# A change to a kernel

A Trainium2 kernel in raw Bass. Each change is traced through the code before it is run; then its result is given, and at the end why.

## The inputs

The reference program's inputs, by name, type and shape:

~~~text
x: float32 [2, 1024, 256]
ctx_1024: float32 [2, 64, 256]
mask_BxS2_bf1: bool [2, 64]
mask_SxS2_bk1: bool [1024, 64]
mask_BxSxS2_ik1: int32 [2, 1024, 64]
g_xattn: float32 [4]
g_ffn: float32 [4]
L0_xattn_Wq: float32 [256, 256]
L0_xattn_bq: float32 [256]
L0_xattn_Wk: float32 [256, 256]
L0_xattn_bk: float32 [256]
L0_xattn_Wv: float32 [256, 256]
L0_xattn_bv: float32 [256]
L0_xattn_Wo: float32 [256, 256]
L0_xattn_bo: float32 [256]
L0_xattn_gamma: float32 [256]
L0_xattn_beta: float32 [256]
L0_ffn_Wr: float32 [256, 8]
L0_ffn_br: float32 [8]
L0_ffn_W1: float32 [8, 256, 1024]
L0_ffn_b1: float32 [8, 1024]
L0_ffn_W2: float32 [8, 1024, 256]
L0_ffn_b2: float32 [8, 256]
L1_xattn_Wq: float32 [256, 256]
L1_xattn_bq: float32 [256]
L1_xattn_Wk: float32 [256, 256]
L1_xattn_bk: float32 [256]
L1_xattn_Wv: float32 [256, 256]
L1_xattn_bv: float32 [256]
L1_xattn_Wo: float32 [256, 256]
L1_xattn_bo: float32 [256]
L1_ffn_Wg: float32 [8, 256, 1024]
L1_ffn_Wu: float32 [8, 256, 1024]
L1_ffn_Wd: float32 [8, 1024, 256]
L2_xattn_Wq: float32 [256, 256]
L2_xattn_Wk: float32 [256, 256]
L2_xattn_Wv: float32 [256, 256]
L2_xattn_wq_h: float32 [256, 16]
L2_xattn_bq_h: float32 [16]
L2_xattn_wk_h: float32 [256, 16]
L2_xattn_bk_h: float32 [16]
L2_xattn_wv_h: float32 [256, 16]
L2_xattn_bv_h: float32 [16]
L2_xattn_Wo: float32 [256, 256]
L2_ffn_router_w: float32 [8, 256]
L2_ffn_w1: float32 [8, 256, 1024]
L2_ffn_b1: float32 [8, 1024]
L2_ffn_w2: float32 [8, 1024, 256]
L2_ffn_b2: float32 [8, 256]
L3_xattn_wq_kernel: float32 [256, 256]
L3_xattn_wq_bias: float32 [256]
L3_xattn_wk_kernel: float32 [256, 256]
L3_xattn_wk_bias: float32 [256]
L3_xattn_wv_kernel: float32 [256, 256]
L3_xattn_wv_bias: float32 [256]
L3_xattn_wo_kernel: float32 [256, 256]
L3_xattn_wo_bias: float32 [256]
L3_ffn_gate_w: float32 [256, 8]
L3_ffn_gate_b: float32 [8]
L3_ffn_w1: float32 [8, 256, 1024]
L3_ffn_b1: float32 [8, 1024]
L3_ffn_w2: float32 [8, 1024, 256]
L3_ffn_b2: float32 [8, 256]
~~~

## The kernel

This version passes the check below. Parts that the changes do not touch are left out, as marked.

~~~python
from contextlib import ExitStack
import numpy as np
import concourse.bass as bass
from concourse import mybir
ALU = mybir.AluOpType
ACT = mybir.ActivationFunctionType
AX = mybir.AxisListType
F32 = mybir.dt.float32
F32R = mybir.dt.float32r
BF16 = mybir.dt.bfloat16
U8 = mybir.dt.uint8
I32 = mybir.dt.int32
U32 = mybir.dt.uint32
P = 128
B, SEQ, D = 2, 1024, 256
S2 = 64
T = B * SEQ
NT = T // P
TB = NT // B
KD = D // P
GROUP = 4
GT = GROUP * P
NG = NT // GROUP
H, HD = 16, 16
HC = P // HD
# ... lines 26 to 29 left out
VC = 2 * HD
# ... lines 31 to 39 left out
PAIRED = 2 * GT
# ... lines 41 to 60 left out
def build(nc, a, out, subs):
    with ExitStack() as ctx:
        def sb(name, shape, dt=F32, stack=ctx):
            return stack.enter_context(nc.sbuf_tensor(name, shape, dt))
# ... lines 65 to 68 left out
        xT = sb("xT", [P, KD, T])
# ... lines 70 to 91 left out
        ps = ctx.enter_context(nc.psum_tensor("ps", [P, 8, 512], F32))
# ... lines 93 to 121 left out
        xflat = xT[:, :, :].rearrange("p k t -> p (k t)")
# ... lines 123 to 128 left out
        with ExitStack() as attn_mem:
            def asb(name, shape, dt=F32):
                return sb(name, shape, dt, attn_mem)
            ctxD = asb("ctxD", [P, KD, B, 2, S2])
# ... lines 133 to 140 left out
            kblk = sb("kblk", [P, B, KD, HC, S2], stack=mha_mem)
            vblk = sb("vblk", [P, B, PAIRS, VC], stack=mha_mem)
            hones = sb("hones", [P, 2, HD], stack=mha_mem)
# ... lines 144 to 147 left out
            wh = sb("wh", [P, 3, KD, HD], stack=a2_mem)
            wqkv = sb("wqkv", [P, 3, KD, HD], stack=a2_mem)
            wo8 = sb("wo8", [P, D], stack=a2_mem)
            bh = sb("bh", [HD, 2], stack=a2_mem)
            bvh = sb("bvh", [P, HD], stack=a2_mem)
            khT = sb("khT", [HD, B, S2], stack=a2_mem)
            vh = sb("vh", [P, B, HD + 1], stack=a2_mem)
            qhT = sb("qhT", [HD, T], stack=a2_mem)
            oh8 = sb("oh8", [P, NT, HC, HD], stack=a2_mem)
            rs2 = sb("rs2", [P, 2, PAIRS], stack=a2_mem)
            ot8 = sb("ot8", [P, 2, P], stack=a2_mem)
        with ExitStack() as a0_mem:
# ... lines 160 to 166 left out
            kv0 = asb("kv0", [P, B, KD, D])
            ksum0 = asb("ksum0", [P, B, KD])
            nbcol0 = asb("nbcol0", [P, KD])
            q_pos = asb("q_pos", [P, 2, KD, GT])
            q_neg = asb("q_neg", [P, 2, KD, GT])
            q_den = asb("q_den", [P, 2, KD, GT])
            q_inv = asb("q_inv", [P, 2, KD, GT])
            q_o = asb("q_o", [P, KD, GT])
        xTh = sb("xTh", [P, KD, T], F32R)
        xTl = sb("xTl", [P, KD, T], F32R)
        h_act = sb("h_act", [P, 2, GT])
        logit_rows = sb("logit_rows", [P, NG, P])
        h_hi = sb("h_hi", [P, FH, GT], F32R)
        h_lo = sb("h_lo", [P, FH, GT], F32R)
# ... lines 181 to 199 left out
        tr_done, xt_done, xl_done = sem("tr_done"), sem("xt_done"), sem("xl_done")
        x_done, link_s, out_done = sem("x_done"), sem("link_s"), sem("out_done")
# ... lines 202 to 212 left out
        p_early, p_up, p_copy, p_sum, p_act, p_h, p_hi, p_lo, p_down, p_y = (
            sem(f"p_{n}") for n in ("early", "up", "copy", "sum", "act", "h", "hi", "lo", "down", "y"))
# ... lines 215 to 219 left out
        in_moe, zeroed = sem("in_moe"), sem("zeroed")
# ... lines 221 to 223 left out
        r_item, r_code, r_hot, r_tok, ln_kept = sem("r_item"), sem("r_code"), sem("r_hot"), sem("r_tok"), sem("ln_kept")
        x_tr, x_hi, x_lo, y_out, y_tr, y_copied = (
            sem(n) for n in ("x_tr", "x_hi", "x_lo", "y_out", "y_tr", "y_copied"))
        m_act, y_half = sem("m_act"), sem("y_half")
        x_in = [sem("x_in0"), sem("x_in1")]
        y_st = [sem("y_st0"), sem("y_st1")]
        fetched = [sem(f"fetched{g}") for g in range(NG)]
# ... lines 231 to 236 stand in the diff
        H_BANK = {"11": 4, "12": 4, "22": 5, "21": 3}
        def x_block(kj, tp):
            k, j = int(kj[0]) - 1, int(kj[1]) - 1
            return xT[:, k, (2 * tp + j) * GT:(2 * tp + j + 1) * GT]
        def x_operand(half, op, tp):
            o, cols = X_OPS[op], slice(tp * GT, (tp + 1) * GT)
            if o < 4:
                return (xTh, xTl)[half][:, o // 2, o % 2 * PAIRED + tp * GT:o % 2 * PAIRED + (tp + 1) * GT]
# ... lines 245 to 283 left out
        def _(sp):
# ... lines 285 to 299 left out
            def zero_outputs():
                sp.wait_ge(zeroed, 1)
                for l in (2, 3):
                    for h in range(TOPK[l]):
                        sp.dma_start(y_tok[l].rearrange("(h p c) d -> h p c d", h=TOPK[l], p=P)[h],
                                     zero_row.unsqueeze(1).to_broadcast([P, T // P, D])).then_inc(zeroed, 16)
# ... lines 306 to 335 left out
            def load_wat(n):
                if n > 0:
                    before = max(l for l in range(n) if f"attn{l}" in N)
                    sp.wait_ge(x_done, NT * (N[f"attn{before}"] + 1))
# ... lines 340 to 348 left out
            def load_vectors(layer):
                if layer == 3 and "attn1" in N:
                    sp.wait_ge(x_done, NT * (N["attn1"] + 1))
# ... lines 352 to 355 left out
                if layer == 1:
                    sp.dma_start(mask8[:, 0:B, :], a["mask_BxS2_bf1"].rearrange("(o b) s -> o b s", o=1).to_broadcast([P, B, S2])).then_inc(in_mask, 16)
# ... lines 358 to 376 left out
            def load_attn2(n):
                sp.wait_ge(p_up, 12 * 2 * UNITS)
                sp.dma_start(wh[:, :, :, :], a["attn2_heads"].rearrange("i (k p) j -> p i k j", p=P)).then_inc(in_a2, 16)
                sp.dma_start(bh[:, :], a["attn2_bias"]).then_inc(in_a2, 16)
                sp.dma_start(bvh[:, :], row(a["L2_xattn_bv_h"], HD)).then_inc(in_a2, 16)
# ... lines 382 to 412 left out
            for g in range(NG):
                sp.wait_ge(x_done, NT * (len(subs) - 1) + (g + 1) * GROUP)
# ... lines 415 to 417 left out
        def _(pool):
# ... lines 419 to 425 left out
            pool.affine_select(out=ident[:, :], in_=ident[:, :], compare_op=ALU.not_equal, fill=1.0,
                               base=0, pattern=[[-1, P]], channel_multiplier=1).then_inc(const_done, 1)
            pool.affine_select(out=hmask[:, :], in_=hmask[:, :], compare_op=ALU.is_ge, fill=0.0,
                               base=0, pattern=[[-HD, HC]], channel_multiplier=1).then_inc(const_done, 1)
            pool.wait_ge(const_done, 8)
            pool.affine_select(out=hmask[:, :], in_=hmask[:, :], compare_op=ALU.is_ge, fill=0.0,
                               base=HD - 1, pattern=[[HD, HC]], channel_multiplier=-1).then_inc(const_done, 1)
# ... lines 433 to 445 left out
            pool.affine_select(out=tri[:, :], in_=tri[:, :], compare_op=ALU.is_ge, fill=0.0,
# ... lines 447 to 454 left out
            pool.tensor_scalar(nbcol0[:, :], bcol0[:, :], -1.0, None, ALU.mult).then_inc(a0_beta, 1)
            pool.tensor_scalar(brow0[:, 3:5, :], brow0[:, 3:5, :], gates[:, 0:1], None, ALU.mult).then_inc(a0_beta, 1)
# ... lines 457 to 469 left out
            def tables(layer, m):
# ... lines 471 to 478 left out
                pool.tensor_scalar(brow[:, 2, :], brow[:, 1, :], gates[:, layer:layer + 1], None, ALU.mult).then_inc(m_bo, 1)
                pool.wait_ge(f_up, CHUNKS[name] + COUNTS[name][2])
                for r in range(2):
                    pool.tensor_copy(ctxD[:, :, :, r, :], ctxT[:, :, :].rearrange("p k (b s) -> p k b s", b=B)).then_inc(m_tab, 1)
# ... lines 483 to 500 left out
            def ffn1(n):
# ... lines 502 to 537 left out
                pool.memset(zero_row, 0.0).then_inc(zeroed, 1)
# ... lines 539 to 541 left out
            def moe(layer):
                name = f"ffn{layer}"
                nth, items, tiles, on_pool = MOE.index(layer), ITEMS[layer], IR[layer] // P, not LOW_ON_VECTOR[layer]
# ... lines 545 to 564 left out
                if layer > 0:
                    pool.wait_ge(zeroed, 1 + 16 * 3)
# ... lines 567 to 592 left out
            if "attn2" in N:
                pool.wait_ge(p_up, 12 * 2 * UNITS)
                for r in range(2):
                    pool.tensor_copy(ctxD[:, :, :, r, :], ctxT[:, :, :].rearrange("p k (b s) -> p k b s", b=B)).then_inc(a2_pool, 1)
                pool.memset(vh[:, :, HD:HD + 1], 1.0).then_inc(a2_pool, 1)
# ... lines 598 to 604 left out
        def _(pe):
# ... lines 606 to 608 left out
            def fill(bank, count):
                for _ in range(count):
                    pe.matmul(ps[:, bank, 0:2 * P], filler[:, 0:P], filler, start=True, stop=True)
            def turn_norm(n, wide=False, after=None):
                for g in range(NG):
                    pe.wait_ge(ln_done, NT * n + GROUP * (g + 1))
                    if g >= 2 and not wide:
                        pe.wait_ge(xt_done, NG * n + g - 1)
# ... lines 617 to 625 left out
            def turn_group(n, g):
                banks = TURN_BANK[n][g % 2]
                pe.wait_ge(ln_done, NT * n + GROUP * (g + 1))
                if g >= 2:
                    pe.wait_ge(xt_done, NG * n + g - 1)
# ... lines 631 to 635 left out
            def logits_group(layer, n, g):
                if g == 0:
                    pe.wait_ge(in_moe, 16 * 11)
                pe.wait_ge(xt_done, NG * n + g + 1)
                if g == 0 and n == 1:
                    pe.wait_ge(a0_res, NT)
                for k in range(KD):
                    for t in range(GROUP):
                        i = g * GROUP + t
                        last = mm(ps[t * ER:(t + 1) * ER, 5 if g % 2 == 0 else 4 if n == 1 else 6, g * P:(g + 1) * P], wr[:, layer, k, :], xT[:, k, i * P:(i + 1) * P], k == 0, k == KD - 1)
                last.then_inc(r_lt, 1)
            def logits_back(layer, n, g):
                pe.wait_ge(r_lc, NG * MOE.index(layer) + g + 1)
# ... lines 649 to 651 left out
            def logits_step(layer, n, g):
# ... lines 653 to 655 left out
                if g == NG - 1:
                    fill(3 if n == 1 else 7, 6)
# ... lines 658 to 663 left out
            fill(6, 28)
            def attn0():
                def turn(g):
                    pe.wait_ge(ln_done, GROUP * (g + 1))
                    if g >= 2:
                        pe.wait_ge(xt_done, g - 1)
# ... lines 670 to 674 left out
                def query(s):
                    pe.wait_ge(xt_done, s + 1)
                    if s > 0:
                        pe.wait_ge(a0_r, 5 * s - 1)
                    blk = slice(s * GT, (s + 1) * GT)
                    for c in range(KD):
                        for k in range(KD):
                            last = mm(ps[:, c, :], wat[:, 0, k, c * P:(c + 1) * P], xT[:, k, blk], k == 0, k == KD - 1)
                    last.then_inc(a0_q, 1)
                def numerator(s):
                    b = s * B // NG
# ... lines 686 to 701 left out
                fill(7, 8)
                pe.wait_ge(in_wat, 64)
                query(0)
# ... lines 705 to 711 left out
                fill(7, 10)
                query(1)
                pe.wait_ge(a0_k, 2)
                for b in range(B):
# ... lines 716 to 718 left out
                pe.wait_ge(xt_done, NG)
                for b in range(B):
# ... lines 721 to 726 left out
                for s in range(NG):
                    numerator(s)
                    if s + 2 < NG:
                        query(s + 2)
                    fill(7, A0_FILLS[s])
                    project(s)
                for g in range(NG):
                    if g >= 2:
                        fill(3, 20)
# ... lines 736 to 740 left out
            def mha(layer, m, n):
# ... lines 742 to 747 left out
                for b in range(B):
# ... lines 749 to 751 left out
                pe.wait_ge(x_done, NT * (n - 1) + GROUP + 2)
                fill(0, 14)
# ... lines 754 to 758 left out
                def query(i, first=False):
                    if not first:
                        pe.wait_ge(m_min, base + i)
                    for c in range(KD):
                        for k in range(KD):
                            last = mm(ps[:, 0, c * P:(c + 1) * P], wat[:, 0, k, c * P:(c + 1) * P], xT[:, k, bass.ts(i, P)], k == 0, k == KD - 1)
                    last.then_inc(m_q, 1)
                def scores(i, first=False):
                    pe.wait_ge(m_qt, 2 * (base + i + 1))
                    if not first:
                        pe.wait_ge(m_min, base + i)
                    for c in range(KD):
                        for r in range(STRIPS):
                            d = slice(r * SP_ROWS, (r + 1) * SP_ROWS)
                            last = mm(ps[:, r, D + c * P:D + (c + 1) * P], qt[d, 0, c, :],
                                      kblk[d, i // TB, c, r * SP_HEADS:(r + 1) * SP_HEADS, :], True, True)
                            if c == KD - 1:
                                last.then_inc(m_s, 1)
# ... lines 777 to 790 left out
                def output(i):
                    pe.wait_ge(m_ot, base + i + 1)
                    if n > 0 or not isinstance(i, int) or i > 0:
                        pe.wait_ge(x_done, NT * n + i)
# ... lines 795 to 797 left out
                def step(i, j, first=False, ahead=True):
                    if ahead:
                        query(i + 2)
                    else:
                        pe.wait_ge(m_min, base + NT)
                        fill(0, 6)
                    turn_probs(i, j)
                    if not ahead:
                        fill(0, 6)
                    if ahead:
                        scores(i + 2)
# ... lines 809 to 811 left out
                pe.wait_ge(xt_done, NG * n + 1)
                query(0, True)
                scores(0, True)
                fill(7, 8)
                turn_group(n, 1)
                fill(7, 6)
                turn_group(n, 2)
                turn_group(n, 3)
                query(1)
                scores(1)
                pe.wait_ge(xt_done, NG * (n + 1))
                fill(7, 10)
# ... lines 824 to 828 left out
                fill(0, 6)
                output(NT - 1)
                fill(0, 26)
            def ffn1(n):
# ... lines 833 to 855 left out
                def group(u, z, tp, first=False, fresh_x=False, fresh_next=False, end=False):
# ... lines 857 to 861 left out
                    if first:
                        pe.wait_ge(xt_done, NG * n + 3)
# ... lines 864 to 866 left out
                    if first:
                        fill(UC, 24)
# ... lines 869 to 884 left out
                    if not first:
                        pe.wait_ge(p_wdown, u + tp)
                        if fresh_x:
                            pe.wait_ge(xt_done, NG * (n + 1))
# ... lines 889 to 893 left out
                    if first:
                        pe.wait_ge(xt_done, NG * (n + 1))
                        fill(7, 40)
# ... lines 897 to 933 left out
                def back(i, bank, at):
                    for d in range(KD):
                        last = pe.transpose(ps[:, bank, at * D + d * P:at * D + (d + 1) * P], xT[:, d, i * P:(i + 1) * P], ident[:, :])
# ... lines 937 to 954 left out
                pe.wait_ge(x_done, NT * n + GROUP)
                for i in range(3 * GROUP, NT):
                    back(i, BACK[i // 2], i % 2)
            def moe(layer, n):
                name = f"ffn{layer}"
                nth, cap, items, tiles = MOE.index(layer), CAP[layer], ITEMS[layer], IR[layer] // P
                if layer:
                    turn_norm(n, after=lambda g: logits_step(layer, n, g))
                fill(7, 24 if TOPK[layer] == 1 else 42)
# ... lines 964 to 973 left out
                fill(7, {0: 44, 2: 28, 3: 42}[layer])
# ... lines 975 to 983 left out
                fill(4, 44)
# ... lines 985 to 990 left out
                def up(e, s, f, start=False):
# ... lines 992 to 998 left out
                    tok = slice(s * GT * 2, s * GT * 2 + cap)
# ... lines 1000 to 1027 left out
                def expert(e, s, start=False, end=False):
                    for f in range(FC):
# ... lines 1030 to 1032 left out
                        elif not start:
# ... lines 1034 to 1041 left out
                fill(4, 10)
# ... lines 1043 to 1059 left out
            def attn2(n):
                pe.wait_ge(in_wat, 64 * WAT[2])
                pe.wait_ge(in_a2, 48)
                for i in range(3):
                    for c in range(KD):
                        for k in range(KD):
                            last = mm(ps[:, 6, (i * KD + c) * HD:(i * KD + c + 1) * HD], wat[:, i, k, c * P:(c + 1) * P],
                                      wh[:, i, k, :], k == 0, k == KD - 1)
                last.then_inc(a2_w, 1)
                pe.wait_ge(a2_wc, 1)
                pe.wait_ge(a2_pool, 2)
                for k in range(KD):
                    mm(ps[0:HD, 7, 0:P], wqkv[:, 1, k, :], ctxT[:, k, :], k == 0, k == KD - 1)
                for b in range(B):
# ... lines 1074 to 1088 stand in the diff
                    pe.wait_ge(xt_done, NG * n + g + 1)
                    if g >= 2:
                        pe.wait_ge(a2_qc, g - 1)
                    for k in range(KD):
                        last = mm(ps[0:HD, A2_Q[g], :], wqkv[:, 0, k, :], xT[:, k, g * GT:(g + 1) * GT], k == 0, k == KD - 1)
                    last.then_inc(a2_q, 1)
                def scores(h):
                    pe.wait_ge(a2_qc, 2 * (h + 1))
                    pe.wait_ge(a2_kvb, 3)
                    for t in range(TB):
                        i = h * TB + t
                        last = mm(ps[:, A2_S[h], t * S2:(t + 1) * S2], qhT[:, i * P:(i + 1) * P], khT[:, h, :], True, True)
                    last.then_inc(a2_s, 1)
# ... lines 1102 to 1104 left out
                        i = h * TB + 2 * q
                        last = pe.transpose(ps[:, A2_PTR[h], q * P:(q + 1) * P], sc[:, 0, i:i + 2, :], ident[:, :])
                    last.then_inc(a2_ptr, 1)
                def values(h):
                    pe.wait_ge(a2_pt, h + 1)
                    for q in range(PAIRS // 2):
                        for r in range(2):
                            half = slice(r * S2, (r + 1) * S2)
# ... lines 1113 to 1125 stand in the diff
                scores(1)
                values(0)
                fill(0, 6)
                for i in range(NT + 1):
                    if i == 2:
                        turn_probs(1)
                    if i == 3:
                        values(1)
                    if i < NT:
                        pe.wait_ge(a2_oh, 2 * (i // TB + 1))
                        if i >= 2:
                            pe.wait_ge(a2_ot, i - 1)
                        pe.transpose(ps[:, A2_TR[i % 2], 0:P], oh8[:, i, :, :], ident[:, :]).then_inc(a2_tr, 1)
                    if i > 0:
                        pe.wait_ge(a2_ot, i)
                        if i > 2:
                            pe.wait_ge(x_done, NT * n + i - 2)
# ... lines 1143 to 1149 stand in the diff
                moe(2, N["ffn2"])
            if "attn3" in N:
                mha(3, 1, N["attn3"])
            if "ffn3" in N:
                moe(3, N["ffn3"])
        @block.scalar
        def _(act):
            act.wait_ge(in_gate, 32)
            act.activation(gates[:, :], gates_raw[:, :], ACT.Tanh).then_inc(gates_done, 1)
            act.wait_ge(ctx_tr, 1)
            act.activation(ctxT[:, :, :], ps[:, 7, 0:D].rearrange("p (k s) -> p k s", k=KD), ACT.Copy).then_inc(ctxT_done, 1)
            def copy_turned(n, dst, wide=False):
                for g in range(NG):
                    act.wait_ge(tr_done, NG * n + g + 1)
                    act.activation(dst[:, :, g * GT:(g + 1) * GT], ps[:, (g if wide else g % 2) * 2:(g if wide else g % 2) * 2 + 2, :],
                                   ACT.Copy).then_inc(xt_done, 1)
            act.wait_ge(const_done, 9)
            def copy_group(n, g):
                act.wait_ge(tr_done, NG * n + g + 1)
                low, high = TURN_BANK[n][g % 2]
                act.activation(xT[:, :, g * GT:(g + 1) * GT], ps[:, low:high + 1, :], ACT.Copy).then_inc(xt_done, 1)
# ... lines 1171 to 1176 left out
            def norm_rstd(n, g):
                group_rstd(norm_no(n, g), g)
# ... lines 1179 to 1182 left out
            def copy_logits(layer, n, g):
                act.wait_ge(r_lt, NG * MOE.index(layer) + g + 1)
                act.activation(logit_rows[:, g, :], ps[:, 5 if g % 2 == 0 else 4 if n == 1 else 6, g * P:(g + 1) * P], ACT.Copy).then_inc(r_lc, 1)
            def attn0():
                def copy(g):
                    act.wait_ge(tr_done, g + 1)
                    act.activation(xT[:, :, g * GT:(g + 1) * GT], ps[:, 2 + g % 2 * 2:4 + g % 2 * 2, :], ACT.Copy).then_inc(xt_done, 1)
# ... lines 1190 to 1197 left out
                def denominator(s):
                    b = s * B // NG
# ... lines 1200 to 1212 left out
                copy(0)
                group_rstd(2, 2)
                copy(1)
# ... lines 1216 to 1220 left out
                copy(2)
                copy(3)
# ... lines 1223 to 1225 left out
                for s in range(NG):
# ... lines 1227 to 1230 left out
                    if s > 0:
                        norm_rstd(1, s - 1)
# ... lines 1233 to 1238 left out
            def mha(layer, m, n):
# ... lines 1240 to 1244 left out
                def query(i):
                    act.wait_ge(m_q, base + i + 1)
                    for c in range(KD):
                        act.activation(qt[:, 0, c, :], ps[:, 0, c * P:(c + 1) * P], ACT.Identity, bias=bcol[:, c:c + 1]).then_inc(m_qt, 1)
# ... lines 1249 to 1251 left out
                def probs(i):
                    act.wait_ge(m_ptr, base + i + 1)
                    for half in range(2):
                        act.activation(pt[:, half * 4:(half + 1) * 4, :], ps[:, 4 + half, :].rearrange("p (q t) -> p q t", q=4),
                                       ACT.Copy).then_inc(m_pt, 1)
# ... lines 1257 to 1261 left out
                def step(i, j, queries=True, more=True, rstds=False, norms=None):
                    if queries:
                        query(i + 2)
# ... lines 1265 to 1267 left out
                    if rstds:
                        for g in range(NG - 1):
                            norm_rstd(n + 1, g)
# ... lines 1271 to 1273 left out
                norm_rstd(n, 0)
                norm_rstd(n, 1)
                copy_group(n, 0)
                query(0)
                norm_rstd(n, 2)
                copy_group(n, 1)
                norm_rstd(n, 3)
                copy_group(n, 2)
                copy_group(n, 3)
                query(1)
# ... lines 1284 to 1292 left out
                if soon:
                    norm_tiles(1, 6, 3 * GROUP)
                    norm_rstd(n + 1, NG - 1)
            def ffn1(n):
                act.preload_act_table(ACT.Silu)
                def copy(g):
                    act.wait_ge(tr_done, NG * n + g + 1)
                    act.activation(xT[:, :, g * GT:(g + 1) * GT], ps[:, 2 * g:2 * g + 2, :], ACT.Copy).then_inc(xt_done, 1)
                def x_high(op, tp):
# ... lines 1302 to 1304 left out
                    else:
                        act.wait_ge(xt_done, NG * n + 2 * tp + int(op[1]))
                        src = x_block(op, tp)
                    act.activation(x_operand(0, op, tp), src, ACT.Copy).then_inc(p_xhi, 1)
                def keep(G, m, i):
# ... lines 1310 to 1317 left out
                    act.activation(dst, ps[:, 3 * m + (1 if i == 2 else 2), :], ACT.Copy).then_inc(p_copy, 1)
# ... lines 1319 to 1326 left out
                def high(G, c):
                    act.wait_ge(p_h, 4 * G + CHUNK[c])
                    act.activation(h_hi[:, SLOT[c], :], ps[:, H_BANK[c], :], ACT.Copy).then_inc(p_hi, 1)
# ... lines 1330 to 1357 left out
                copy(0)
                copy(1)
                x_high("21", 0)
                x_high("T1", 0)
                copy(2)
                x_high("11", 0)
                x_high("22", 0)
                copy(3)
# ... lines 1366 to 1369 left out
                group(0, first=True, x_next=True)
                group(1)
                with act.Fori(2, 2 * UNITS - 2, 2) as G:
                    for tp in range(2):
                        group(G + tp)
                group(2 * UNITS - 2)
                group(2 * UNITS - 1, end=True)
                silu(2 * UNITS - 1, "21")
# ... lines 1378 to 1387 stand in the diff
                func = {0: ACT.Relu, 2: ACT.Gelu, 3: ACT.Relu}[layer]
                def weights_upper(u, s, q):
                    act.wait_ge(w_in[q], 16 * (LOADS[name][q] + u + 1))
                    act.activation(whi[:, s, q, :], wraw[:, q, :], ACT.Copy).then_inc(w_hi, 1)
                if layer == 0:
                    weights_upper(0, 0, 0)
                    weights_upper(0, 0, 1)
                    norm_rstd(n, NG - 1)
# ... lines 1396 to 1403 left out
                else:
                    if layer == 3:
                        for g in range(NG - 1):
                            norm_rstd(n, g)
                    weights_upper(0, 0, 0)
                    norm_rstd(n, NG - 1)
                    for q in range(1, 4):
                        weights_upper(0, 0, q)
                    for g in range(NG):
                        act.wait_ge(tr_done, NG * n + g + 1)
                        act.activation(xT[:, :, g * GT:(g + 1) * GT], ps[:, g % 2 * 2:g % 2 * 2 + 2, :], ACT.Copy).then_inc(xt_done, 1)
# ... lines 1415 to 1421 left out
                def rows_upper(e, s):
                    act.wait_ge(x_tr, EXPERTS[name] + e + 1)
                    act.activation(xTh[:, :, s * GT * 2:s * GT * 2 + cap], ps[:, 6:8, 0:cap], ACT.Copy).then_inc(x_hi, 1)
                def hidden(e, f, ex, start=False):
# ... lines 1426 to 1431 left out
                    act.activation(h_hi[:, f % 4, 0:cap], ps[:, f % 2, 0:cap], ACT.Copy).then_inc(f_hi, 1)
# ... lines 1433 to 1455 left out
                moe(0, N["ffn0"])
            if "attn1" in N:
                mha(1, 0, N["attn1"])
            if "ffn1" in N:
                ffn1(N["ffn1"])
            def attn2(n):
                def query(g):
                    act.wait_ge(a2_q, g + 1)
# ... lines 1464 to 1470 stand in the diff
                    act.activation(sc[:, 0, tiles, :], sc[:, 0, tiles, :], ACT.Exp).then_inc(a2_exp, 1)
                def probs(h):
                    act.wait_ge(a2_ptr, h + 1)
# ... lines 1474 to 1486 stand in the diff
                    if i == 1:
                        exps(1)
                    if i == 2:
                        probs(1)
                    act.wait_ge(a2_tr, i + 1)
# ... lines 1492 to 1499 stand in the diff
                moe(2, N["ffn2"])
            if "attn3" in N:
                mha(3, 1, N["attn3"])
            if "ffn3" in N:
                moe(3, N["ffn3"])
        @block.vector
        def _(dve):
# ... lines 1507 to 1517 left out
            def norm_group(n, g):
                dve.wait_ge(std_done, norm_no(n, g) + 1)
                for i in range(g * GROUP, (g + 1) * GROUP):
                    dve.tensor_scalar(lnx[:, i, :], xs[:, i, :], mv[:, i, 0:1], st_rstd[:, i:i + 1],
                                      ALU.subtract, ALU.mult).then_inc(ln_done, 1)
            def norm(n):
                for g in range(NG):
                    norm_group(n, g)
            def shift(n, g):
                four = slice(g * GROUP, (g + 1) * GROUP)
                dve.wait_ge(std_done, norm_no(n, g) + 1)
                dve.scalar_tensor_tensor(out=nmr[:, four], in0=mv[:, four, 0], scalar=-1.0, in1=st_rstd[:, four],
                                         op0=ALU.mult, op1=ALU.mult).then_inc(nmr_done, 1)
            def next_stats(n, i):
                if n + 1 < len(subs):
                    dve.wait_ge(x_done, NT * n + i + 1)
                    dve.bn_stats(bn[:, i, :], xs[:, i, :]).then_inc(bn_done, 1)
            def attn0():
                def first_norm(g):
                    dve.wait_ge(std_done, g + 1)
                    for i in range(g * GROUP, (g + 1) * GROUP):
                        dve.tensor_scalar(lnx[:, i, :], xs[:, i, :], mv[:, i, 0:1], st_rstd[:, i:i + 1],
                                          ALU.subtract, ALU.mult).then_inc(ln_done, 1)
# ... lines 1541 to 1543 left out
                def quotient(s):
                    dve.wait_ge(a0_den, 4 * (s + 1))
                    dve.wait_ge(a0_num, s + 2)
                    dve.tensor_tensor(q_o[:, :, :], ps[:, 2:4, :], q_inv[:, s % 2, :, :], ALU.mult).then_inc(a0_o, 1)
# ... lines 1548 to 1557 left out
                def second_norm(s):
                    dve.wait_ge(a0_beta, 2)
                    dve.wait_ge(std_done, NG + 2 * s + 1)
                    for i in range(s * GROUP, (s + 1) * GROUP):
                        dve.scalar_tensor_tensor(out=lnx[:, i, :], in0=lnx[:, i, :], scalar=mv[:, i, 0:1], in1=brow0[:, 3, :],
                                                 op0=ALU.subtract, op1=ALU.mult).then_inc(a0_gam, 1)
                    dve.wait_ge(a0_xb, GROUP * (s + 1))
                    for i in range(s * GROUP, (s + 1) * GROUP):
                        dve.wait_ge(a0_gam, i + 1)
                        dve.scalar_tensor_tensor(out=xs[:, i, :], in0=lnx[:, i, :], scalar=st_rstd[:, i:i + 1], in1=xs[:, i, :],
                                                 op0=ALU.mult, op1=ALU.add).then_inc(x_done, 1)
# ... lines 1569 to 1600 left out
                norm_group(1, NG - 1)
            attn0()
            def add_rows(layer, n, g, split=False):
                dve.wait_ge(fetched[g], 16 * FETCHED[layer])
                for i in range(g * GROUP, (g + 1) * GROUP):
                    ins = dve.scalar_tensor_tensor(out=xs[:, i, :], in0=lnx[:, i, :], scalar=r_w[:, 0, i:i + 1], in1=xs[:, i, :],
                                                   op0=ALU.mult, op1=ALU.add)
                    if TOPK[layer] == 2:
                        link(ins)
                        ins = dve.scalar_tensor_tensor(out=xs[:, i, :], in0=y_second[:, i, :], scalar=r_w[:, 1, i:i + 1], in1=xs[:, i, :],
                                                       op0=ALU.mult, op1=ALU.add)
                    ins.then_inc(x_done, 1)
# ... lines 1613 to 1616 left out
            def mha(layer, m, n):
                dve.wait_ge(m_kt, KD * (m + 1))
                for b in range(B):
                    for c in range(KD):
                        dve.tensor_tensor(kblk[:, b, c, :, :], kt[:, c, b * S2:(b + 1) * S2].unsqueeze(1).to_broadcast([P, HC, S2]),
                                          hmask[:, :].unsqueeze(2).to_broadcast([P, HC, S2]), ALU.mult).then_inc(m_kblk, 1)
# ... lines 1623 to 1625 left out
                for b in range(B):
                    for r in range(2):
                        h = slice(r * S2, (r + 1) * S2)
                        dve.tensor_tensor(vblk[h, b, :, r * HD:(r + 1) * HD],
                                          ps[h, 5, b * D:(b + 1) * D].rearrange("p (q r d) -> p q r d", r=2, d=HD)[:, :, r, :],
                                          brow[h, 0, :].rearrange("p (q r d) -> p q r d", r=2, d=HD)[:, :, r, :],
                                          ALU.add).then_inc(m_kblk, 1)
                base = NT * m
                def bounds_of_mask():
                    dve.wait_ge(in_mask, 16 * MASKS[layer])
                    if layer == 1:
                        nb = B
                        src = mask8[:, 0:B, :]
# ... lines 1639 to 1641 left out
                    link(dve.tensor_scalar(bmask[:, 0:nb, :], src, 0.0, BIG, ALU.not_equal, ALU.mult))
# ... lines 1643 to 1652 left out
                def heads(i):
                    dve.wait_ge(m_rs, base + i + 1)
                    dve.tensor_tensor(ot[:, :, :], ps[:, 6, 0:D].rearrange("p (c t) -> p c t", c=KD), rden[:, :, :], ALU.mult).then_inc(m_ot, 1)
                def residual(i):
                    dve.wait_ge(m_proj, base + i + 1)
                    dve.wait_ge(m_bo, (NT + 1) * m + i + 2)
                    dve.scalar_tensor_tensor(out=xs[:, i, :], in0=ps[:, 7, 0:D], scalar=gates[:, layer:layer + 1], in1=xs[:, i, :],
                                             op0=ALU.mult, op1=ALU.add).then_inc(x_done, 1)
# ... lines 1661 to 1669 left out
                for g in range(NG):
                    add_rows(layer - 1, n - 1, g, split=True)
                    if g > 0:
                        norm_group(n, g - 1)
# ... lines 1674 to 1676 left out
                norm_group(n, NG - 1)
# ... lines 1678 to 1692 left out
                step(NT - 2, 0, ahead=False)
                step(NT - 1, 1, ahead=False)
                if not soon:
                    for g in range(NG - 1):
                        norm_moments(n + 1, g)
                residual(NT - 1)
                next_stats(n, NT - 1)
                norm_moments(n + 1, NG - 1)
# ... lines 1701 to 1706 stand in the diff
                                3: (x_block("22", tp), x_block("12", tp)), 4: (x_block("21", tp), x_sums[:, 1, :])}[i]
                    if i in (2, 4):
                        dve.wait_ge(p_xsum, 4 * tp + i - 1)
                    dve.tensor_tensor(x_sums[:, i - 1, :], lhs, rhs, ALU.subtract).then_inc(p_xsum, 1)
                def x_low(op, tp):
                    dve.wait_ge(p_xhi, 7 * tp + X_OPS[op] + 1)
                    src = x_sums[:, int(op[1]) - 1, :] if op[0] == "T" else x_block(op, tp)
                    dve.tensor_tensor(x_operand(1, op, tp), src, x_operand(0, op, tp).bitcast(F32), ALU.subtract).then_inc(p_xlo, 1)
# ... lines 1715 to 1721 left out
                def product(G, c):
# ... lines 1723 to 1728 left out
                    dve.tensor_tensor(bank, h_act[:, c in ("12", "21"), :], bank, ALU.mult).then_inc(p_h, 1)
# ... lines 1730 to 1733 left out
                def add_up(G, tp, j, fresh=False):
                    dve.wait_ge(p_down, 2 * G + j + 1)
                    blk = slice((2 * tp + j) * GT, (2 * tp + j + 1) * GT)
                    if fresh:
                        dve.tensor_copy(xT[:, :, blk], ps[:, 6:8, :]).then_inc(p_y, 1)
                    else:
                        dve.tensor_tensor(xT[:, :, blk], xT[:, :, blk], ps[:, 6:8, :], ALU.add).then_inc(p_y, 1)
                def group(G, tp, first=False, fresh=False, x_next=False, x_now=False):
# ... lines 1742 to 1755 left out
                    if x_next:
                        dve.wait_ge(xt_done, NG * (n + 1))
# ... lines 1758 to 1777 left out
                dve.wait_ge(xt_done, NG * n + 2)
# ... lines 1779 to 1783 left out
                dve.wait_ge(xt_done, NG * n + 3)
# ... lines 1785 to 1799 left out
                lower(2 * UNITS - 1, "21")
                for i in range(NT):
                    if i in (3, 6):
                        add_up(2 * UNITS - 1, 1, i // 6)
                    dve.wait_ge(f_back, i // 2 + 1)
                    dve.scalar_tensor_tensor(out=xs[:, i, :], in0=ps[:, BACK[i // 2], i % 2 * D:(i % 2 + 1) * D], scalar=gates[:, 5:6], in1=xs[:, i, :],
                                             op0=ALU.mult, op1=ALU.add).then_inc(x_done, 1)
                    if i > 0:
# ... lines 1808 to 1813 stand in the diff
                return v.unsqueeze(2).to_broadcast([P, NT, k])
            def per_expert(v):
                return v.unsqueeze(1).to_broadcast([P, NT, E])
            def choose(mark, scores, top):
                link(dve.scalar_tensor_tensor(out=r_key[:, :, :], in0=scores, scalar=top, in1=per_expert(desc[:, :]), op0=ALU.is_equal, op1=ALU.mult))
                link(dve.tensor_reduce(r_k[:, :], r_key[:, :, :], AX.X, ALU.max))
                return dve.tensor_tensor(mark, r_key[:, :, :], per_token(r_k[:, :]), ALU.is_equal)
            def first_rows_of_items():
# ... lines 1822 to 1829 left out
                link(dve.tensor_tensor(r_grid[:, 0:E, :], r_grid[:, 0:E, :], r_items[:, :].unsqueeze(1).to_broadcast([P, E, E]), ALU.mult))
# ... lines 1831 to 1835 left out
                link(dve.tensor_scalar(r_count[:, :], r_count[:, :], float(IR[0]), -1.0, ALU.mult, ALU.add))
                return r_count[:, :]
            def route(layer, nth, n, meanwhile):
# ... lines 1839 to 1851 left out
                if two:
                    link(choose(r_oh1[:, :, :], r_p[:, :, :], 0.0))
                    link(dve.scalar_tensor_tensor(out=r_pos[:, :, :], in0=r_oh1[:, :, :], scalar=-BIG, in1=r_p[:, :, :], op0=ALU.mult, op1=ALU.add))
# ... lines 1855 to 1868 left out
                if layer:
                    dve.tensor_scalar(r_keep[:, :, :], rank, float(CAP[layer]), FAR, ALU.is_gt, ALU.mult).then_inc(link_s, 1)
# ... lines 1871 to 1874 left out
                for c, mark in enumerate(chosen):
                    link(dve.tensor_tensor(r_key[:, :, :], mark, r_pos[:, :, :], ALU.mult))
# ... lines 1877 to 1888 left out
                dve.tensor_tensor(code[:, :, 0, :], code[:, :, 1, :], per_tile(token_code[:, 2 - TOPK[layer]:2, :]), ALU.mult).then_inc(r_code, 1)
                dve.wait_ge(r_code, 2 * nth + 1)
                dve.tensor_scalar(code[:, :, 1, :], code[:, :, 1, :], own_lane[:, 0:1], None, ALU.mult).then_inc(r_code, 1)
# ... lines 1892 to 1900 left out
            def weigh(layer, nth):
# ... lines 1902 to 1906 left out
                if two:
                    link(dve.tensor_tensor(r_key[:, :, :], r_oh2[:, :, :], r_e[:, :, :], ALU.mult))
                    link(dve.tensor_reduce(r_k[:, :], r_key[:, :, :], AX.X, ALU.add))
                    link(dve.tensor_tensor(r_top[:, 1, :], r_k[:, :], r_top[:, 0, :], ALU.mult))
                    link(dve.tensor_tensor(r_s[:, :], r_top[:, 0, :], r_top[:, 1, :], ALU.add))
                    link(dve.reciprocal(r_s[:, :], r_s[:, :]))
                    link(dve.tensor_tensor(r_top[:, :, :], r_top[:, :, :], r_s[:, :].unsqueeze(1).to_broadcast([P, 2, NT]), ALU.mult))
                link(dve.scalar_tensor_tensor(out=r_w[:, k, :], in0=r_top[:, k, :], scalar=gates[:, 4 + layer:5 + layer],
                                              in1=r_kept[:, k, :], op0=ALU.mult, op1=ALU.mult))
# ... lines 1916 to 1922 stand in the diff
                        dve.wait_ge(w_hi, PIECES[name] + q + 1)
                        dve.tensor_tensor(wlo[:, 0, q, :], wraw[:, q, :], whi[:, 0, q, :].bitcast(F32), ALU.subtract).then_inc(w_lo, 1)
                weights_lower(0, 1)
                route(layer, nth, n, lambda: weights_lower(2, 3))
                weigh(layer, nth)
                if cap < IR[layer]:
                    link(dve.memset(y_t[:, :, cap:SLOTS], 0.0))
                def rows_lower(e, s):
                    dve.wait_ge(x_hi, EXPERTS[name] + e + 1)
                    tok = slice(s * GT * 2, s * GT * 2 + cap)
# ... lines 1933 to 1984 left out
            def attn2(n):
# ... lines 1986 to 1994 left out
                def heads(h):
                    half = PAIRS // 2
                    av = ps[:, A2_AV[h]:A2_AV[h] + 2, 0:half * (HD + 1)].rearrange("p r (q v) -> p r q v", q=half)
                    dve.wait_ge(a2_av, h + 1)
                    dve.reciprocal(rs2[:, :, h * half:(h + 1) * half], av[:, :, :, HD]).then_inc(a2_rs, 1)
                    dve.wait_ge(a2_rs, h + 1)
                    for r in range(2):
                        dve.tensor_tensor(oh8[:, h * TB:(h + 1) * TB, :, :].rearrange("p (q r) h j -> p q r h j", r=2)[:, :, r, :, :],
# ... lines 2003 to 2019 stand in the diff
                bound(0)
                dve.wait_ge(in_wat, 64 * WAT[2])
                dve.tensor_tensor(wo8[:, :], wat[:, 3, 0, :], wat[:, 3, 1, :], ALU.add).then_inc(a2_mask, 1)
                bound(1)
                heads(0)
                for i in range(NT):
                    if i == 4:
                        heads(1)
                    dve.wait_ge(a2_proj, i + 1)
                    dve.scalar_tensor_tensor(out=xs[:, i, :], in0=ps[:, A2_PROJ[i % 2], 0:D], scalar=gates[:, 2:3], in1=xs[:, i, :],
                                             op0=ALU.mult, op1=ALU.add).then_inc(x_done, 1)
                    if i > 0:
# ... lines 2032 to 2037 stand in the diff
                attn2(N["attn2"])
            if "ffn2" in N:
                moe(2, N["ffn2"])
            if "attn3" in N:
                mha(3, 1, N["attn3"])
            if "ffn3" in N:
                moe(3, N["ffn3"])
# ... lines 2045 to 2049 left out
def kernel(**inputs):
# ... lines 2051 to 2058 left out
    for layer, names in ((1, "L1_xattn_b{}"), (3, "L3_xattn_w{}_bias")):
# ... lines 2060 to 2063 left out
    for layer in (0, 1):
# ... lines 2065 to 2068 left out
    for layer, (router, w, b) in {0: ("L0_ffn_Wr", "W", "b"), 2: ("L2_ffn_router_w", "w", "b"), 3: ("L3_ffn_gate_w", "w", "b")}.items():
# ... lines 2070 to 2078 left out
    out = nc.dram_tensor("out", (B, SEQ, D), F32, kind="ExternalOutput").ap()
# ... lines 2080 to 2082 left out
~~~

## The check

Each version is built for the chip and then run in the instruction-level simulator with its race detector on. The run must end, and the outputs must be finite and agree with the reference within bounds. A version can fail by a data race, a semaphore race, a deadlock, NaN or inf, wrong values, a read of memory that it has not written, or a refusal by the build. The simulator fills memory that was never written with NaN and refuses most reads of bytes that still belong to an earlier tile.

## Change 1, to the kernel above

~~~diff
--- before.py
+++ after.py
@@ -231,6 +231,7 @@
         a2_w, a2_wc, a2_kv, a2_kvb, a2_mask, a2_pool, in_a2 = (sem(f"a2_{n}") for n in ("w", "wc", "kv", "kvb", "mask", "pool", "in"))
         a2_q, a2_qc, a2_s, a2_min, a2_max, a2_sub, a2_exp, a2_ptr, a2_pt, a2_av, a2_rs, a2_oh, a2_tr, a2_ot, a2_proj = (
             sem(f"a2_{n}") for n in ("q", "qc", "s", "min", "max", "sub", "exp", "ptr", "pt", "av", "rs", "oh", "tr", "ot", "proj"))
+        A2_TURN = (4, 6, 0, 2)
         A2_Q, A2_S, A2_PTR, A2_AV, A2_TR, A2_PROJ = (4, 5, 4, 5), (6, 7), (0, 5), (1, 3), (0, 6), (1, 2)
         SLOT = {"11": 0, "12": 1, "21": 2, "22": 3}
         BACK = (1, 2, 4, 0, 5, 3, 1, 2)
@@ -1074,15 +1075,15 @@
                     for k in range(KD):
                         last = mm(ps[:, 6, b * HD:(b + 1) * HD], ctxD[:, k, b, :, :], wqkv[:, 2, k, :], k == 0, k == KD - 1)
                 last.then_inc(a2_kv, 1)
-                pe.wait_ge(x_done, NT * n - 2)
-                fill(0, 24)
                 def turn(g):
                     pe.wait_ge(ln_done, NT * n + GROUP * (g + 1))
-                    if g >= 2:
-                        pe.wait_ge(xt_done, NG * n + g - 1)
+                    if g == 1:
+                        pe.wait_ge(a2_kvb, 3)
+                    else:
+                        pe.wait_ge(x_done, NT * (n - 1) + {0: 10, 2: 14, 3: 16}[g])
                     for t in range(GROUP):
                         for k in range(KD):
-                            last = pe.transpose(ps[:, g % 2 * 2 + k, t * P:(t + 1) * P],
+                            last = pe.transpose(ps[:, A2_TURN[g] + k, t * P:(t + 1) * P],
                                                 lnx[:, g * GROUP + t, k * P:(k + 1) * P], ident[:, :])
                     last.then_inc(tr_done, 1)
                 def query(g):
@@ -1113,13 +1114,13 @@
                             last = mm(ps[:, A2_AV[h] + r, q * (HD + 1):(q + 1) * (HD + 1)], pt[half, h * PAIRS // 2 + q, :], vh[half, h, :], True, True)
                     last.then_inc(a2_av, 1)
                 turn(0)
+                query(0)
                 turn(1)
-                query(0)
                 query(1)
+                scores(0)
                 turn(2)
+                query(2)
                 turn(3)
-                scores(0)
-                query(2)
                 query(3)
                 fill(3, 6)
                 turn_probs(0)
@@ -1143,7 +1144,7 @@
                         if i == 1:
                             pe.wait_ge(a2_mask, 1)
                         mm(ps[:, A2_PROJ[(i - 1) % 2], 0:D], ot8[:, (i - 1) % 2, :], wo8[:, :], True, True).then_inc(a2_proj, 1)
-                fill(7, 40)
+                fill(7, 10)
             if "attn2" in N:
                 attn2(N["attn2"])
             if "ffn2" in N:
@@ -1378,10 +1379,11 @@
                 high(2 * UNITS - 1, "22")
                 high(2 * UNITS - 1, "21")
                 act.preload_act_table_set("natural_log_exp_and_others")
+                norm_rstd(n + 1, 0)
+                norm_rstd(n + 1, 1)
                 act.wait_ge(a2_w, 1)
                 act.activation(wqkv[:, :, :, :], ps[:, 6, 0:3 * KD * HD].rearrange("p (i k j) -> p i k j", i=3, k=KD), ACT.Copy).then_inc(a2_wc, 1)
-                for g in range(NG):
-                    norm_rstd(n + 1, g)
+                norm_rstd(n + 1, 2)
             def moe(layer, n):
                 name = f"ffn{layer}"
                 nth, cap, items, tiles = MOE.index(layer), CAP[layer], ITEMS[layer], IR[layer] // P
@@ -1464,7 +1466,7 @@
                     act.activation(qhT[:, g * GT:(g + 1) * GT], ps[0:HD, A2_Q[g], :], ACT.Identity, bias=bh[:, 0:1]).then_inc(a2_qc, 1)
                 def copy(g):
                     act.wait_ge(tr_done, NG * n + g + 1)
-                    act.activation(xT[:, :, g * GT:(g + 1) * GT], ps[:, g % 2 * 2:g % 2 * 2 + 2, :], ACT.Copy).then_inc(xt_done, 1)
+                    act.activation(xT[:, :, g * GT:(g + 1) * GT], ps[:, A2_TURN[g]:A2_TURN[g] + KD, :], ACT.Copy).then_inc(xt_done, 1)
                 def exps(h):
                     act.wait_ge(a2_sub, h + 1)
                     tiles = slice(h * TB, (h + 1) * TB)
@@ -1474,13 +1476,14 @@
                     act.activation(pt[:, h * PAIRS // 2:(h + 1) * PAIRS // 2, :], ps[:, A2_PTR[h], :].rearrange("p (q t) -> p q t", q=PAIRS // 2),
                                    ACT.Copy).then_inc(a2_pt, 1)
                 copy(0)
+                query(0)
                 copy(1)
-                query(0)
+                norm_rstd(n, NG - 1)
                 query(1)
                 copy(2)
-                copy(3)
                 query(2)
                 exps(0)
+                copy(3)
                 query(3)
                 probs(0)
                 for i in range(NT):
@@ -1492,8 +1495,8 @@
                     if i >= 2:
                         act.wait_ge(a2_proj, i - 1)
                     act.activation(ot8[:, i % 2, :], ps[:, A2_TR[i % 2], 0:P], ACT.Copy).then_inc(a2_ot, 1)
-                    if i in (7, 11, 15):
-                        norm_rstd(n + 1, (i - 7) // 4)
+                    if i in (6, 10, 14):
+                        norm_rstd(n + 1, (i - 6) // 4)
             if "attn2" in N:
                 attn2(N["attn2"])
             if "ffn2" in N:
@@ -1701,6 +1704,13 @@
                 if soon:
                     dve.wait_ge(ln_done, NT * (n + 1) + 3 * GROUP)
                     norm_group(n + 1, NG - 1)
+            def keys_of_attn2():
+                dve.wait_ge(in_a2, 48)
+                dve.wait_ge(a2_pool, 3)
+                dve.wait_ge(a2_kv, 1)
+                dve.tensor_scalar(khT[:, :, :], ps[0:HD, 7, 0:P].rearrange("p (b s) -> p b s", b=B), bh[:, 1:2], 0.25, ALU.add, ALU.mult).then_inc(a2_kvb, 1)
+                for b in range(B):
+                    dve.tensor_tensor(vh[:, b, 0:HD], ps[:, 6, b * HD:(b + 1) * HD], bvh[:, :], ALU.add).then_inc(a2_kvb, 1)
             def ffn1(n):
                 def x_sum(i, tp):
                     lhs, rhs = {1: (x_block("12", tp), x_block("11", tp)), 2: (x_block("22", tp), x_sums[:, 0, :]),
@@ -1808,6 +1818,12 @@
                         next_stats(n, i - 1)
                     if i in (4, 8, 12):
                         norm_moments(n + 1, i // 4 - 1)
+                    if i == 5:
+                        dve.wait_ge(zeroed, 1 + 16 * 3)
+                    if i == 12:
+                        keys_of_attn2()
+                    if i in (5, 10, 14):
+                        norm_group(n + 1, (5, 10, 14).index(i))
                 next_stats(n, NT - 1)
                 norm_moments(n + 1, NG - 1)
             def per_token(v, k=E):
@@ -1916,7 +1932,9 @@
             def moe(layer, n):
                 name = f"ffn{layer}"
                 nth, cap, items, tiles = MOE.index(layer), CAP[layer], ITEMS[layer], IR[layer] // P
-                if layer:
+                if layer == 2:
+                    norm_group(n, NG - 1)
+                elif layer == 3:
                     norm(n)
                 def weights_lower(*pieces):
                     for q in pieces:
@@ -2003,17 +2021,7 @@
                                           av[:, r, :, 0:HD].unsqueeze(2).to_broadcast([P, half, HC, HD]),
                                           rs2[:, r, h * half:(h + 1) * half].unsqueeze(2).unsqueeze(3).to_broadcast([P, half, HC, HD]),
                                           ALU.mult).then_inc(a2_oh, 1)
-                dve.wait_ge(zeroed, 1 + 16 * 3)
-                norm_group(n, 0)
-                norm_group(n, 1)
-                dve.wait_ge(in_a2, 48)
-                dve.wait_ge(a2_pool, 3)
-                dve.wait_ge(a2_kv, 1)
-                dve.tensor_scalar(khT[:, :, :], ps[0:HD, 7, 0:P].rearrange("p (b s) -> p b s", b=B), bh[:, 1:2], 0.25, ALU.add, ALU.mult).then_inc(a2_kvb, 1)
-                for b in range(B):
-                    dve.tensor_tensor(vh[:, b, 0:HD], ps[:, 6, b * HD:(b + 1) * HD], bvh[:, :], ALU.add).then_inc(a2_kvb, 1)
-                norm_group(n, 2)
-                norm_group(n, 3)
+                norm_group(n, NG - 1)
                 dve.wait_ge(in_mask, 16 * MASKS[2])
                 link(dve.tensor_scalar(bmask[:, 0:TB, :], mask8[:, :, :], 0.0, BIG, ALU.is_equal, ALU.mult))
                 link(dve.tensor_scalar(bmask[:, 0:TB, :], bmask[:, 0:TB, :], MASKED[2], None, ALU.add))
@@ -2032,6 +2040,8 @@
                         next_stats(n, i - 1)
                     if i in (4, 8, 12):
                         norm_moments(n + 1, i // 4 - 1)
+                    if i in (7, 11, 15):
+                        norm_group(n + 1, i // 4 - 1)
                 next_stats(n, NT - 1)
                 norm_moments(n + 1, NG - 1)
             if "attn2" in N:
~~~

### Trace

1. Hunks in order.
- New tuple `A2_TURN = (4, 6, 0, 2)`: first bank per attn2 turn group.
- PE `attn2`: the `x_done` wait and `fill(0, 24)` go. `turn(g)` gets new waits and banks 4-5, 6-7, 0-1, 2-3.
- PE order becomes turn0, query0, turn1, query1, scores0, turn2, query2, turn3, query3. The tail `fill(7, 40)` becomes `fill(7, 10)`.
- ACT `ffn1` tail: rstd groups 0 and 1, the wqkv copy, then group 2.
- ACT `attn2`: `copy` reads the new banks, its calls are reordered, group 3's rstd moves in, and the later rstds go to i = 6, 10, 14.
- DVE: new `keys_of_attn2`, called at i = 12 of the ffn1 tail. `zeroed` is waited at 5; `norm_group(n + 1, ·)` runs at 5, 10, 14.
- DVE `moe`: layer 2 norms group 3 only.
- DVE `attn2`: only group 3 of its own norm remains; the next norm's groups run at i = 7, 11, 15.

2. Are the turn banks free of ffn1's readers? `BACK = (1, 2, 4, 0, 5, 3, 1, 2)`. Bank 4 holds tiles 4-5 and bank 5 tiles 8-9, so turn 0's threshold of 10 covers both. Bank 0 holds tiles 6-7 and bank 1 last holds 12-13, so 14 covers turn 2. Bank 3 holds 10-11 and bank 2 last holds 14-15, so 16 covers turn 3. Here n is attn2's index, so `NT * (n - 1)` is the count at the start of ffn1. Turn 1 takes banks 6-7, whose kv results DVE reads in `keys_of_attn2`; `pe.wait_ge(a2_kvb, 3)` follows all three of those reads.

3. Does the new DVE wait at i = 12 deadlock? `keys_of_attn2` needs `a2_kv`, which needs `a2_wc`. ACT reaches the wqkv copy after rstds 0 and 1, whose moments DVE makes at i = 4 and 8. PE reaches the kv matmuls after the backs, whose printed wait is four finished tiles. Rstd 2 comes after the copy, and its moments come at i = 12, before the `keys_of_attn2` call. `norm_group(n + 1, 2)` at 14 then finds its rstd. ACT's last `high` precedes DVE's `lower(2 * UNITS - 1, "21")`, so rstd 0 is reachable before i = 5. The SP and Pool order ahead of `in_a2` and `zeroed` is left out, so nothing is claimed about it.

4. Memory and operands of the moved code. `khT` and `vh` are now written at i = 12, in space that may overlap FFN buffers. The last `add_up` runs at i = 6 and waits for the last `p_down`, so the down matmuls have finished. `copy(0)` overwrites xT block 0 after turn 0, which follows every `back` read on PE, and the Trainium skill (TensorE: Matmul & The Clock Gate) says matmuls complete in program order. The key ops read PSUM on VectorE with at most one PSUM tensor input, which is legal.

5. Banks inside attn2.
- `query(0)` writes bank 4 after waiting for `xt_done` of copy 0. `query(2)` and `query(3)` wait for `a2_qc` 1 and 2 before reusing banks 4 and 5.
- `scores(0)` writes bank 6, read by copy 1. `query(1)`, earlier on PE, waited for `xt_done` NG*n+2.
- `turn_probs(0)` uses bank 0 and `values(0)` banks 1-2; `query(2)` and `query(3)` waited for copies 2 and 3.

6. Waits between ACT, DVE and PE in attn2. ACT `exps(0)` stands before `copy(3)`. It needs DVE's `bound(0)`, which needs `scores(0)`, issued before turn 2. DVE's `norm_group(n, 3)` precedes `bound(0)` and needs the rstd that ACT makes after `copy(1)`; turn 1 does not need group 3. No cycle there. In the tile loop, ACT at i = 6 needs the moments of DVE i = 4, which need projection 4, which needs `a2_ot` 5, already given. Trips 10 and 14 have the same spacing, and DVE 7, 11, 15 use rstds from ACT 6, 10, 14.

7. What did the old norm of ffn2 order? Formerly `norm(n)` in DVE `moe(2)` ran after every attn2 residual, so the wait in `turn_norm`, `pe.wait_ge(ln_done, NT * n + GROUP * (g + 1))`, also implied that all `A2_PROJ` reads were finished. Now group 0's increments come after DVE i = 7, and group 1's after i = 11.

8. Follow PE through the end. At i = 15 it projects tile 14 into bank `A2_PROJ[0]` = 1. At i = 16 it waits for `a2_ot` 16 and `x_done` NT*n+14, meaning residuals 0 to 13, and projects tile 15 into bank 2. Then come `fill(7, 10)` and `moe(2)`, whose first step is `turn_norm`. Its ACT reader is `ps[:, g % 2 * 2:g % 2 * 2 + 2, :]`, so group 0 goes to banks 0-1 and group 1 to banks 2-3.

9. Is anything left to hold turn 0 behind residual 14? That residual reads `ps[:, A2_PROJ[0], 0:D]`, bank 1, after `a2_proj` 15. The wait on `ln_done` for group 0 was met at DVE i = 7, and the g >= 2 wait does not apply. Of PE's last waits, `a2_ot` 16 needs ACT i = 15, which waits only for `a2_tr` 16 and `a2_proj` 14. ACT's rstd at i = 14 needs the moments of DVE i = 12. None implies residual 14. Group 1 likewise writes bank 2, its `ln_done` wait met at DVE i = 11, while residual 15 reads bank 2 at DVE i = 15. Only group 2's norm follows residual 15.

10. Could bank 0 or the filler rescue it? Bank 0's last reader, the ACT copy of tile 14, is covered by `a2_ot` 16. Bank 7 has no live reader. The filler takes time but orders nothing. The inner lines of `turn_norm` after its waits are left out; the printed waits stand at the head of each group and name neither `x_done` nor `a2_proj`. The Trainium skill (PSUM — Partial Sum Buffer) says a TensorE write and a VectorE read of one bank and quadrant at once collide, and that hardware does not arbitrate. Here the same columns 0:256 are also overwritten.

11. The `lnx` writes at i = 7 and 11 follow the turns' reads through `tr_done`, the queries, scores and projections. Layer 3 keeps `norm(n)`.

12. Weighing: the early parts of the change hold by printed waits. Moving ffn2's norm into attn2's loop takes away the ordering between the last two projections' DVE reads in banks 1 and 2 and PE's transposes for ffn2. The forecast is a data race there, on PSUM, before any wrong value is compared. The doubt that remains is a wait in the unseen lines.

Verdict before the run: it fails with a data race (chance of passing: 11 in 100).

### Result

The version failed with a data race.

~~~text
PsumBankConflict: PSUM bank conflict (core 0): PE WRITE(ps) and the earlier DVE READ(ps) both use PSUM bank 1, partitions 0-31, and nothing orders them: the earlier instruction is DVE instruction #1808 and engine PE is only synchronized with DVE instructions through #1806.
Prior Instruction I-11408 : DVE TensorScalarPtr wait:S[a2_proj]>=15 out=[dt.float32@xs_set+3584:[[4096, 128], [1, 256]]] in=[dt.float32@ps_set+512:[[4096, 128], [1, 256]], dt.float32@gates_set+2:[[8, 128], [1, 1]], dt.float32@xs_set+3584:[[4096, 128], [1, 256]]] op0=AluOpType.mult reverse0=False op1=AluOpType.add reverse1=False apply_transpose=False is_tensor_scalar_addr=False is_scalar_tensor_tensor=True is_tensor_tensor_scan=False negate_second_output=False  update:S[x_done]++1
Current Instruction I-4953 :  PE Matmult out=[dt.float32@ps_set+512:[[4096, 128], [1, 128]]] in=[dt.float32@ident_set:[[128, 128], [1, 128]], dt.float32@lnx_set+128:[[4096, 128], [1, 128]]] start_tensor_calc=True stop_tensor_calc=True is_transpose=True tile_size=(128, 128) tile_position=(0, 0) 
~~~

## Trying a fix

Step 9 found this fault: DVE instruction #1808, waiting for `a2_proj` 15, is residual 14 reading bank 1; PE's `lnx_set` transpose is turn 0 of ffn2. PE needs both last residuals counted in `x_done`, covering bank 2 too, before `moe(2)`.

~~~diff
--- before.py
+++ after.py
@@ -1146,4 +1146,5 @@
                         mm(ps[:, A2_PROJ[(i - 1) % 2], 0:D], ot8[:, (i - 1) % 2, :], wo8[:, :], True, True).then_inc(a2_proj, 1)
                 fill(7, 10)
+                pe.wait_ge(x_done, NT * (n + 1))
             if "attn2" in N:
                 attn2(N["attn2"])
~~~

Each residual adds one to `x_done`, so `NT * (n + 1)` covers residuals 14 and 15 and frees banks 1 and 2. All 16 projections are issued before the wait, and DVE's rstds at i = 7 and 11 need none of PE's later work, so no cycle appears. The remaining risk is a second fault in ffn2's left-out lines, where something may have relied on the old late norm. Passing is likely. Chance of passing: 85 in 100.

The patched version passed the check.

The run confirms that one wait removes the reported race and that no cycle follows; the patched version was not run on a chip. It cures the fault and keeps all of change 1. It orders slightly more than the reported race needs: group 0 needs 15 residuals and now waits for 16. The run does not show whether group 1 needed the wait too. Moving the norms of groups 0 to 2 back behind attn2's loop would restore the order too, but would take back part of the change. The try misnames the work of DVE at i = 7 and 11: it is `norm_group`, while the rstds are made by ACT at i = 6, 10 and 14.

## Why change 1 failed

Before change 1, `norm(n)` ran in `moe(2)` after attn2's loop, so PE's wait on `ln_done` for group 0 stood behind every residual. That order went with the move to i = 7. The deciding rule is the message's own: a PE write and an earlier DVE read use one PSUM bank and quadrant, and nothing orders them. The Trainium skill (PSUM — Partial Sum Buffer) says that a TensorE write and a VectorE read of one bank and quadrant at once collide, with no arbitration. A chip would be harmed whenever the two overlap.

The trace in hindsight. Steps 7 to 9 decided it, with the lost ordering and the wait that stops at residual 13.

Step 9 is false in "Only group 2's norm follows residual 15": group 3's does too, through `norm_group(n, NG - 1)` in `moe(2)`. The finding does not depend on it.

Steps 3 and 10, and step 9 for its second pair, rested partly on left-out lines. The message settles step 10's doubt: nothing unseen in `turn_norm` orders the reported pair. The patched version passes with one added wait, so the simulator found no cycle in the reordered waits of steps 3 and 6 and no race in steps 2, 4 and 5.

Step 9's second pair, residual 15 in bank 2 against group 1, is ordered in the patched version; neither run shows whether it was open before. If the left-out lines of `turn_norm` or `logits_step` wait on `xt_done` between the two groups, that wait stood behind ACT's `norm_rstd(n, NG - 1)`, and so likely behind residual 15.

To carry over. When a producer's increments are moved earlier, check which other reads the consumer's wait on that semaphore used to cover: here the last PSUM reads of the loop, in banks the next stage overwrites.
